# A change to a kernel

A Trainium2 kernel in Tile for eight cores. Each change is traced through the code before it is run; then its result is given, and at the end why.

## The inputs

From the reference program:

~~~python
kernel_name = 'mk_adaln_ffn_d1_seqx_r4_ca6032'
~~~

The reference program's inputs, by name, type and shape, before any split over the cores:

~~~text
x: bfloat16 [8, 512, 256]
cond_256: bfloat16 [8, 64]
L0_cond_q_right: bfloat16 [4, 64]
L0_cond_spectral_gate: bfloat16 [1, 1, 1, 64]
L0_ffn_W_in: bfloat16 [256, 256]
L0_ffn_b_in: bfloat16 [256]
L0_ffn_W_gate: bfloat16 [256, 8]
L0_ffn_b_gate: bfloat16 [8]
L0_ffn_W1: bfloat16 [8, 256, 1024]
L0_ffn_b1: bfloat16 [8, 1024]
L0_ffn_W2: bfloat16 [8, 1024, 256]
L0_ffn_b2: bfloat16 [8, 256]
L0_ffn_W_out: bfloat16 [256, 256]
L0_ffn_b_out: bfloat16 [256]
~~~

## The kernel

This version passes the check below.

~~~python
import concourse.bass as bass
import concourse.tile as tile
from concourse import mybir
BF = mybir.dt.bfloat16
F32 = mybir.dt.float32
ALU = mybir.AluOpType
ACT = mybir.ActivationFunctionType
AX = mybir.AxisListType
PSUM = bass.MemoryType.PSUM
def input_shard_spec():
    return {"x": (("core_a", "core_b", "hbm"), None, None)}
def kernel(tc, ins, outs):
    nc = tc.nc
    out = outs[0]
    ins = {k: v[:] for k, v in ins.items()}
    x = ins["x"]
    with (
        tc.sbuf_pool(name="const", bufs=1) as cp,
        tc.sbuf_pool(name="work", bufs=3) as wp,
        tc.psum_pool(name="ps", bufs=5) as pp,
        tc.psum_pool(name="acc", bufs=1) as pacc,
    ):
        condT = cp.tile([128, 8], BF, name="condT")
        qT = cp.tile([128, 4], BF, name="qT")
        gT = cp.tile([128, 1], BF, name="gT")
        with nc.allow_non_contiguous_dma("tiny transposed loads"):
            for h in range(2):
                s = slice(64 * h, 64 * h + 64)
                nc.scalar.dma_start(out=condT[s, :], in_=ins["cond_256"].rearrange("r d -> d r"))
                nc.scalar.dma_start(out=qT[s, :], in_=ins["L0_cond_q_right"].rearrange("r d -> d r"))
                nc.scalar.dma_start(out=gT[s, :], in_=ins["L0_cond_spectral_gate"].rearrange("a b c d -> d (a b c)"))
        x_sb = cp.tile([128, 4, 256], BF, name="x_sb")
        nc.sync.dma_start(out=x_sb[:], in_=x[0].rearrange("(i p) d -> p i d", p=128))
        win = cp.tile([128, 2, 256], BF, name="win")
        nc.sync.dma_start(out=win[:], in_=ins["L0_ffn_W_in"].rearrange("(k p) c -> p k c", p=128))
        wgate = cp.tile([128, 2, 8], BF, name="wgate")
        nc.sync.dma_start(out=wgate[:], in_=ins["L0_ffn_W_gate"].rearrange("(k p) c -> p k c", p=128))
        bin_ = cp.tile([128, 2], BF, name="bin_")
        with nc.allow_non_contiguous_dma("bias columns"):
            nc.sync.dma_start(out=bin_[:], in_=ins["L0_ffn_b_in"].rearrange("(k p) -> p k", p=128))
        bgate = cp.tile([1, 8], BF, name="bgate")
        nc.sync.dma_start(out=bgate[:], in_=ins["L0_ffn_b_gate"].unsqueeze(0))
        W1 = [cp.tile([128, 2, 1024], BF, name=f"w1_{e}") for e in range(8)]
        W2 = [cp.tile([128, 8, 256], BF, name=f"w2_{e}") for e in range(8)]
        b1 = cp.tile([128, 8, 8], BF, name="b1")
        b2 = cp.tile([8, 256], BF, name="b2")
        wout = cp.tile([128, 2, 256], BF, name="wout")
        bout = cp.tile([1, 256], BF, name="bout")
        with nc.allow_non_contiguous_dma("bias columns"):
            nc.gpsimd.dma_start(out=b1[:], in_=ins["L0_ffn_b1"].rearrange("e (t p) -> p e t", p=128))
        nc.gpsimd.dma_start(out=b2[:], in_=ins["L0_ffn_b2"])
        nc.gpsimd.dma_start(out=wout[:], in_=ins["L0_ffn_W_out"].rearrange("(k p) c -> p k c", p=128))
        nc.gpsimd.dma_start(out=bout[:], in_=ins["L0_ffn_b_out"].unsqueeze(0))
        for e in range(8):
            nc.sync.dma_start(out=W1[e][:], in_=ins["L0_ffn_W1"][e].rearrange("(k p) c -> p k c", p=128))
            nc.sync.dma_start(out=W2[e][:], in_=ins["L0_ffn_W2"][e].rearrange("(k p) c -> p k c", p=128))
        identf = cp.tile([128, 128], F32, name="identf")
        nc.gpsimd.memset(identf[:], 0.0)
        nc.gpsimd.affine_select(out=identf[:], in_=identf[:], pattern=[[-1, 128]], compare_op=ALU.not_equal, fill=1.0, base=0, channel_multiplier=1)
        ident = cp.tile([128, 128], BF, name="ident")
        nc.gpsimd.tensor_copy(ident[:], identf[:])
        identd = cp.tile([128, 64], F32, name="identd")
        nc.gpsimd.tensor_add(identd[:], identf[:, 0:64], identf[:, 64:128])
        ones = cp.tile([128, 128], BF, name="ones")
        nc.vector.memset(ones[:], 1.0)
        cf = cp.tile([128, 8], F32, name="cf")
        sq = cp.tile([128, 8], F32, name="sq")
        ss = cp.tile([128, 2], F32, name="ss")
        qf = cp.tile([128, 4], F32, name="qf")
        nc.vector.tensor_copy(cf[:], condT[:])
        nc.vector.tensor_copy(qf[:], qT[:])
        nc.vector.tensor_mul(sq[:], cf[:], cf[:])
        nc.vector.reduce_sum(ss[:, 0:1], sq[:], axis=AX.X)
        nc.vector.tensor_mul(sq[:, 0:4], qf[:], qf[:])
        nc.vector.reduce_sum(ss[:, 1:2], sq[:, 0:4], axis=AX.X)
        nc.vector.tensor_scalar_add(ss[:], ss[:], 1e-8)
        scl = cp.tile([128, 1], F32, name="scl")
        nc.vector.tensor_mul(scl[:], ss[:, 0:1], ss[:, 1:2])
        nc.scalar.sqrt(scl[:], scl[:])
        nc.vector.reciprocal(scl[:], scl[:])
        nc.vector.tensor_mul(scl[:], scl[:], gT[:])
        Lm = cp.tile([128, 16], F32, name="Lm")
        Rm = cp.tile([128, 16], F32, name="Rm")
        def put(eng, m, start, step, n, src, sign):
            dst = m[:, start : start + step * (n - 1) + 1 : step]
            eng.tensor_scalar_mul(dst, src.to_broadcast([128, n]) if n > 1 else src, float(sign))
        for (k, st, sp, n, sg) in [(0, 0, 5, 4, 1), (1, 4, 10, 2, 1), (1, 1, 10, 2, -1), (2, 7, 1, 2, 1), (2, 2, 11, 2, -1), (3, 9, 3, 2, 1), (3, 3, 3, 2, -1)]:
            put(nc.vector, Lm, st, sp, n, cf[:, k : k + 1], sg)
        for (k, st, sp, n, sg) in [(0, 0, 5, 4, 1), (1, 1, 13, 2, 1), (1, 4, 7, 2, -1), (2, 2, 5, 2, 1), (2, 8, 5, 2, -1), (3, 3, 6, 2, 1), (3, 6, 6, 2, -1)]:
            put(nc.vector, Rm, st, sp, n, qf[:, k : k + 1], sg)
        prod = cp.tile([128, 4, 4, 4], F32, name="prod")
        nc.vector.tensor_mul(
            prod[:],
            Lm[:].rearrange("p (i k) -> p i k", k=4).unsqueeze(2).to_broadcast([128, 4, 4, 4]),
            Rm[:].rearrange("p (k j) -> p j k", k=4).unsqueeze(1).to_broadcast([128, 4, 4, 4]),
        )
        A = cp.tile([128, 4, 4], F32, name="A")
        nc.vector.reduce_sum(A[:], prod[:], axis=AX.X)
        AA = cp.tile([128, 2, 4], F32, name="AA")
        nc.vector.tensor_scalar_mul(AA[0:64], A[0:64, 0:4:2, :], scl[0:64])
        nc.vector.tensor_scalar_mul(AA[64:128], A[64:128, 1:4:2, :], scl[64:128])
        T = cp.tile([128, 8, 64], F32, name="T")
        nc.vector.tensor_mul(
            T[:],
            identd[:].unsqueeze(1).to_broadcast([128, 8, 64]),
            AA[:].rearrange("p a b -> p (a b)").unsqueeze(2).to_broadcast([128, 8, 64]),
        )
        Tb = cp.tile([128, 8, 64], BF, name="Tb")
        nc.vector.tensor_copy(Tb[:], T[:])
        Tv = T[:].rearrange("p (k j) d -> p k (j d)", k=2)
        Tbv = Tb[:].rearrange("p (k j) d -> p k (j d)", k=2)
        xT = cp.tile([128, 2, 512], BF, name="xT")
        for k in range(2):
            pt = pp.tile([128, 512], BF, name="ps")
            for i in range(4):
                nc.tensor.transpose(pt[:, 128 * i : 128 * i + 128], x_sb[:, i, 128 * k : 128 * k + 128], ident[:])
            nc.scalar.copy(xT[:, k, :], pt[:])
        winT = cp.tile([128, 2, 256], BF, name="winT")
        pt = pp.tile([128, 512], BF, name="ps")
        for c in range(2):
            for k in range(2):
                nc.tensor.transpose(pt[:, 256 * c + 128 * k : 256 * c + 128 * k + 128], win[:, k, 128 * c : 128 * c + 128], ident[:])
        nc.scalar.copy(winT[:].rearrange("p a b -> p (a b)"), pt[:])
        pg = pp.tile([128, 2, 8], F32, name="ps")
        for k in range(2):
            for c in range(2):
                nc.tensor.matmul(pg[:, k, :], lhsT=winT[:, c, 128 * k : 128 * k + 128], rhs=wgate[:, c, :], start=(c == 0), stop=(c == 1))
        wg1 = cp.tile([128, 2, 8], F32, name="wg1")
        nc.scalar.copy(wg1[:], pg[:])
        pl = pp.tile([128, 2, 8], F32, name="ps")
        for j in range(2):
            for k in range(2):
                nc.tensor.matmul(pl[:, j, :], lhsT=Tv[:, k, 128 * j : 128 * j + 128], rhs=wg1[:, k, :], start=(k == 0), stop=(k == 1))
        wl_hi = cp.tile([128, 2, 8], BF, name="wl_hi")
        wl_lo = cp.tile([128, 2, 8], BF, name="wl_lo")
        nc.vector.tensor_copy(wl_hi[:], pl[:])
        nc.vector.tensor_sub(wl_lo[:], pl[:], wl_hi[:])
        pw = pp.tile([128, 2, 256], F32, name="ps")
        for j in range(2):
            for k in range(2):
                nc.tensor.matmul(pw[:, j, :], lhsT=Tbv[:, k, 128 * j : 128 * j + 128], rhs=win[:, k, :], start=(k == 0), stop=(k == 1))
        weff = cp.tile([128, 2, 256], BF, name="weff")
        nc.scalar.copy(weff[:], pw[:])
        binb = cp.tile([128, 2, 128], BF, name="binb")
        nc.gpsimd.tensor_copy(binb[:], bin_[:].unsqueeze(2).to_broadcast([128, 2, 128]))
        lg = pp.tile([128, 4, 8], F32, name="ps")
        for i in range(4):
            ti = slice(128 * i, 128 * i + 128)
            nc.tensor.matmul(lg[:, i, :], lhsT=ones[0:1, :], rhs=bgate[:], start=True, stop=False)
            for k in range(2):
                nc.tensor.matmul(lg[:, i, :], lhsT=binb[:, k, :], rhs=wgate[:, k, :], start=False, stop=False)
                nc.tensor.matmul(lg[:, i, :], lhsT=xT[:, k, ti], rhs=wl_hi[:, k, :], start=False, stop=False)
                nc.tensor.matmul(lg[:, i, :], lhsT=xT[:, k, ti], rhs=wl_lo[:, k, :], start=False, stop=(k == 1))
        tT = cp.tile([128, 2, 512], BF, name="tT")
        binf = cp.tile([128, 2], F32, name="binf")
        nc.vector.tensor_copy(binf[:], bin_[:])
        b1f = cp.tile([128, 8, 8], F32, name="b1f")
        nc.vector.tensor_copy(b1f[:], b1[:])
        for c in range(2):
            ph = pp.tile([128, 512], F32, name="ps")
            for k in range(2):
                nc.tensor.matmul(ph[:], lhsT=weff[:, k, 128 * c : 128 * c + 128], rhs=xT[:, k, :], start=(k == 0), stop=(k == 1))
            nc.scalar.activation(tT[:, c, :], ph[:], ACT.Identity, bias=binf[:, c : c + 1])
        lgs = cp.tile([128, 4, 8], F32, name="lgs")
        nc.vector.tensor_copy(lgs[:], lg[:])
        srt = cp.tile([128, 4, 8], F32, name="srt")
        for i in range(4):
            nc.vector.max(out=srt[:, i, :], in_=lgs[:, i, :])
        dl = cp.tile([128, 4, 8], F32, name="dl")
        nc.vector.tensor_sub(dl[:], lgs[:], srt[:, :, 0:1].to_broadcast([128, 4, 8]))
        ex = cp.tile([128, 4, 8], F32, name="ex")
        nc.scalar.activation(ex[:], dl[:], ACT.Exp)
        mask = cp.tile([128, 4, 8], F32, name="mask")
        nc.vector.tensor_tensor(mask[:], lgs[:], srt[:, :, 1:2].to_broadcast([128, 4, 8]), op=ALU.is_ge)
        nc.vector.tensor_mul(ex[:], ex[:], mask[:])
        den = cp.tile([128, 4], F32, name="den")
        nc.vector.reduce_sum(den[:], ex[:], axis=AX.X)
        nc.vector.reciprocal(den[:], den[:])
        route = cp.tile([128, 4, 8], BF, name="route")
        nc.vector.tensor_mul(route[:], ex[:], den[:].unsqueeze(2).to_broadcast([128, 4, 8]))
        pr = pp.tile([8, 512], BF, name="ps")
        for i in range(4):
            nc.tensor.transpose(pr[:, 128 * i : 128 * i + 128], route[:, i, :], ident[:])
        rT = cp.tile([8, 512], BF, name="rT")
        nc.vector.tensor_copy(rT[:], pr[:])
        moe = [pacc.tile([128, 512], F32, name=f"moe{c}") for c in range(2)]
        for c in range(2):
            nc.tensor.matmul(moe[c][:], lhsT=b2[:, 128 * c : 128 * c + 128], rhs=rT[:], start=True, stop=False)
        for e in range(8):
            pb = pp.tile([128, 512], F32, name="ps")
            rb = wp.tile([128, 4, 128], BF, name="rb")
            nc.gpsimd.tensor_copy(rb[:], route[:, :, e : e + 1].to_broadcast([128, 4, 128]))
            for i in range(4):
                nc.tensor.matmul(pb[:, 128 * i : 128 * i + 128], lhsT=rb[:, i, :], rhs=ident[:], start=True, stop=True)
            rbc = wp.tile([128, 512], BF, name="rbc")
            nc.vector.tensor_copy(rbc[:], pb[:])
            mids = []
            for t in range(8):
                pm = pp.tile([128, 512], F32, name="ps")
                for k in range(2):
                    nc.tensor.matmul(pm[:], lhsT=W1[e][:, k, 128 * t : 128 * t + 128], rhs=tT[:, k, :], start=(k == 0), stop=(k == 1))
                ma = wp.tile([128, 512], BF, name="ma")
                nc.scalar.activation(ma[:], pm[:], ACT.Relu, bias=b1f[:, e, t : t + 1])
                mid = wp.tile([128, 512], BF, name=f"mid", bufs=10)
                nc.vector.tensor_mul(mid[:], ma[:], rbc[:])
                mids.append(mid)
            for t in range(8):
                for c in range(2):
                    nc.tensor.matmul(moe[c][:], lhsT=W2[e][:, t, 128 * c : 128 * c + 128], rhs=mids[t][:], start=False, stop=(e == 7 and t == 7))
        moeT = cp.tile([128, 2, 512], BF, name="moeT")
        nc.scalar.copy(moeT[:, 0, :], moe[0][:])
        nc.vector.tensor_copy(moeT[:, 1, :], moe[1][:])
        y = cp.tile([128, 4, 256], BF, name="y")
        for i in range(4):
            po = pp.tile([128, 256], F32, name="ps")
            nc.tensor.matmul(po[:], lhsT=ones[0:1, :], rhs=bout[:], start=True, stop=False)
            for c in range(2):
                nc.tensor.matmul(po[:], lhsT=moeT[:, c, 128 * i : 128 * i + 128], rhs=wout[:, c, :], start=False, stop=(c == 1))
            nc.vector.tensor_add(y[:, i, :], po[:], x_sb[:, i, :])
        every = cp.tile([128, 8, 4, 256], BF, name="every")
        with tc.collective(replica_groups=[list(range(8))], shared_outs=[every[:]], sems=1) as cc:
            (recv,) = cc.sems
            inc = cc.remote_dma_broadcast_einops(
                every[:].rearrange("p r i d -> p r (i d)"), y[:].rearrange("p i d -> p (i d)"), remote_sem=recv, repeat="R p f -> S p R f"
            )
            cc.wait_inc(recv, inc, acquire=[every[:]])
        for r in range(8):
            nc.sync.dma_start(out=out[r].rearrange("(i p) d -> p i d", p=128), in_=every[:, r])
~~~

## The check

Each version is built for the chip and then run in the instruction-level simulator with its race detector on. The run must end, and the outputs must be finite and agree with the reference within bounds. A version can fail by a data race, a semaphore race, a deadlock, NaN or inf, wrong values, a read of memory that it has not written, or a refusal by the build. The simulator fills memory that was never written with NaN and refuses most reads of bytes that still belong to an earlier tile. Tile gives a tile its slot at its first write; tiles of one tag take their slots in the order in which the code first writes them, while other ready work may be reordered; a deadlock over slots is found when the kernel is built.

## Change 1, to the kernel above

~~~diff
--- before.py
+++ after.py
@@ -2,11 +2,18 @@
 import concourse.tile as tile
 from concourse import mybir
 BF = mybir.dt.bfloat16
+F16 = mybir.dt.float16
 F32 = mybir.dt.float32
+I32 = mybir.dt.int32
+U32 = mybir.dt.uint32
 ALU = mybir.AluOpType
 ACT = mybir.ActivationFunctionType
 AX = mybir.AxisListType
-PSUM = bass.MemoryType.PSUM
+BLK = 64
+NB = 23
+NBP = NB + 1
+NSLOT = NBP * BLK
+NG = NSLOT // 128
 def input_shard_spec():
     return {"x": (("core_a", "core_b", "hbm"), None, None)}
 def kernel(tc, ins, outs):
@@ -14,209 +21,378 @@
     out = outs[0]
     ins = {k: v[:] for k, v in ins.items()}
     x = ins["x"]
+    V, S, G, PE = nc.vector, nc.scalar, nc.gpsimd, nc.tensor
     with (
         tc.sbuf_pool(name="const", bufs=1) as cp,
         tc.sbuf_pool(name="work", bufs=3) as wp,
-        tc.psum_pool(name="ps", bufs=5) as pp,
-        tc.psum_pool(name="acc", bufs=1) as pacc,
+        tc.tile_pool(name="dram", bufs=1, space=bass.MemoryType.DRAM) as dp,
     ):
-        condT = cp.tile([128, 8], BF, name="condT")
-        qT = cp.tile([128, 4], BF, name="qT")
-        gT = cp.tile([128, 1], BF, name="gT")
+        cq = cp.tile([128, 13], BF, name="cq")
         with nc.allow_non_contiguous_dma("tiny transposed loads"):
             for h in range(2):
                 s = slice(64 * h, 64 * h + 64)
-                nc.scalar.dma_start(out=condT[s, :], in_=ins["cond_256"].rearrange("r d -> d r"))
-                nc.scalar.dma_start(out=qT[s, :], in_=ins["L0_cond_q_right"].rearrange("r d -> d r"))
-                nc.scalar.dma_start(out=gT[s, :], in_=ins["L0_cond_spectral_gate"].rearrange("a b c d -> d (a b c)"))
+                eng = nc.scalar if h else nc.sync
+                eng.dma_start(out=cq[s, 0:8], in_=ins["cond_256"].rearrange("r d -> d r"))
+                eng.dma_start(out=cq[s, 8:12], in_=ins["L0_cond_q_right"].rearrange("r d -> d r"))
+                eng.dma_start(out=cq[s, 12:13], in_=ins["L0_cond_spectral_gate"].rearrange("a b c d -> d (a b c)"))
         x_sb = cp.tile([128, 4, 256], BF, name="x_sb")
         nc.sync.dma_start(out=x_sb[:], in_=x[0].rearrange("(i p) d -> p i d", p=128))
         win = cp.tile([128, 2, 256], BF, name="win")
-        nc.sync.dma_start(out=win[:], in_=ins["L0_ffn_W_in"].rearrange("(k p) c -> p k c", p=128))
+        nc.scalar.dma_start(out=win[:], in_=ins["L0_ffn_W_in"].rearrange("(k p) c -> p k c", p=128))
         wgate = cp.tile([128, 2, 8], BF, name="wgate")
         nc.sync.dma_start(out=wgate[:], in_=ins["L0_ffn_W_gate"].rearrange("(k p) c -> p k c", p=128))
-        bin_ = cp.tile([128, 2], BF, name="bin_")
-        with nc.allow_non_contiguous_dma("bias columns"):
-            nc.sync.dma_start(out=bin_[:], in_=ins["L0_ffn_b_in"].rearrange("(k p) -> p k", p=128))
-        bgate = cp.tile([1, 8], BF, name="bgate")
-        nc.sync.dma_start(out=bgate[:], in_=ins["L0_ffn_b_gate"].unsqueeze(0))
+        rows = cp.tile([1, 264], BF, name="rows")
+        nc.scalar.dma_start(out=rows[:, 0:256], in_=ins["L0_ffn_b_in"].unsqueeze(0))
+        nc.sync.dma_start(out=rows[:, 256:264], in_=ins["L0_ffn_b_gate"].unsqueeze(0))
+        b1 = cp.tile([8, 1024], BF, name="b1")
+        b2 = cp.tile([8, 256], BF, name="b2")
+        wout = cp.tile([128, 2, 256], BF, name="wout")
+        boutb = cp.tile([128, 256], BF, name="boutb")
+        nc.scalar.dma_start(out=b1[:], in_=ins["L0_ffn_b1"])
+        nc.scalar.dma_start(out=b2[:], in_=ins["L0_ffn_b2"])
+        nc.scalar.dma_start(out=wout[:], in_=ins["L0_ffn_W_out"].rearrange("(k p) c -> p k c", p=128))
+        nc.scalar.dma_start(out=boutb[:], in_=ins["L0_ffn_b_out"].unsqueeze(0).to_broadcast([128, 256]))
         W1 = [cp.tile([128, 2, 1024], BF, name=f"w1_{e}") for e in range(8)]
         W2 = [cp.tile([128, 8, 256], BF, name=f"w2_{e}") for e in range(8)]
-        b1 = cp.tile([128, 8, 8], BF, name="b1")
-        b2 = cp.tile([8, 256], BF, name="b2")
-        wout = cp.tile([128, 2, 256], BF, name="wout")
-        bout = cp.tile([1, 256], BF, name="bout")
-        with nc.allow_non_contiguous_dma("bias columns"):
-            nc.gpsimd.dma_start(out=b1[:], in_=ins["L0_ffn_b1"].rearrange("e (t p) -> p e t", p=128))
-        nc.gpsimd.dma_start(out=b2[:], in_=ins["L0_ffn_b2"])
-        nc.gpsimd.dma_start(out=wout[:], in_=ins["L0_ffn_W_out"].rearrange("(k p) c -> p k c", p=128))
-        nc.gpsimd.dma_start(out=bout[:], in_=ins["L0_ffn_b_out"].unsqueeze(0))
-        for e in range(8):
-            nc.sync.dma_start(out=W1[e][:], in_=ins["L0_ffn_W1"][e].rearrange("(k p) c -> p k c", p=128))
-            nc.sync.dma_start(out=W2[e][:], in_=ins["L0_ffn_W2"][e].rearrange("(k p) c -> p k c", p=128))
         identf = cp.tile([128, 128], F32, name="identf")
-        nc.gpsimd.memset(identf[:], 0.0)
-        nc.gpsimd.affine_select(out=identf[:], in_=identf[:], pattern=[[-1, 128]], compare_op=ALU.not_equal, fill=1.0, base=0, channel_multiplier=1)
+        G.memset(identf[:], 0.0)
+        G.affine_select(out=identf[:], in_=identf[:], pattern=[[-1, 128]], compare_op=ALU.not_equal, fill=1.0, base=0, channel_multiplier=1)
         ident = cp.tile([128, 128], BF, name="ident")
-        nc.gpsimd.tensor_copy(ident[:], identf[:])
+        V.tensor_copy(ident[:], identf[:])
         identd = cp.tile([128, 64], F32, name="identd")
-        nc.gpsimd.tensor_add(identd[:], identf[:, 0:64], identf[:, 64:128])
+        V.tensor_add(identd[:], identf[:, 0:64], identf[:, 64:128])
         ones = cp.tile([128, 128], BF, name="ones")
-        nc.vector.memset(ones[:], 1.0)
-        cf = cp.tile([128, 8], F32, name="cf")
-        sq = cp.tile([128, 8], F32, name="sq")
-        ss = cp.tile([128, 2], F32, name="ss")
-        qf = cp.tile([128, 4], F32, name="qf")
-        nc.vector.tensor_copy(cf[:], condT[:])
-        nc.vector.tensor_copy(qf[:], qT[:])
-        nc.vector.tensor_mul(sq[:], cf[:], cf[:])
-        nc.vector.reduce_sum(ss[:, 0:1], sq[:], axis=AX.X)
-        nc.vector.tensor_mul(sq[:, 0:4], qf[:], qf[:])
-        nc.vector.reduce_sum(ss[:, 1:2], sq[:, 0:4], axis=AX.X)
-        nc.vector.tensor_scalar_add(ss[:], ss[:], 1e-8)
-        scl = cp.tile([128, 1], F32, name="scl")
-        nc.vector.tensor_mul(scl[:], ss[:, 0:1], ss[:, 1:2])
-        nc.scalar.sqrt(scl[:], scl[:])
-        nc.vector.reciprocal(scl[:], scl[:])
-        nc.vector.tensor_mul(scl[:], scl[:], gT[:])
-        Lm = cp.tile([128, 16], F32, name="Lm")
-        Rm = cp.tile([128, 16], F32, name="Rm")
-        def put(eng, m, start, step, n, src, sign):
-            dst = m[:, start : start + step * (n - 1) + 1 : step]
-            eng.tensor_scalar_mul(dst, src.to_broadcast([128, n]) if n > 1 else src, float(sign))
-        for (k, st, sp, n, sg) in [(0, 0, 5, 4, 1), (1, 4, 10, 2, 1), (1, 1, 10, 2, -1), (2, 7, 1, 2, 1), (2, 2, 11, 2, -1), (3, 9, 3, 2, 1), (3, 3, 3, 2, -1)]:
-            put(nc.vector, Lm, st, sp, n, cf[:, k : k + 1], sg)
-        for (k, st, sp, n, sg) in [(0, 0, 5, 4, 1), (1, 1, 13, 2, 1), (1, 4, 7, 2, -1), (2, 2, 5, 2, 1), (2, 8, 5, 2, -1), (3, 3, 6, 2, 1), (3, 6, 6, 2, -1)]:
-            put(nc.vector, Rm, st, sp, n, qf[:, k : k + 1], sg)
-        prod = cp.tile([128, 4, 4, 4], F32, name="prod")
-        nc.vector.tensor_mul(
-            prod[:],
-            Lm[:].rearrange("p (i k) -> p i k", k=4).unsqueeze(2).to_broadcast([128, 4, 4, 4]),
-            Rm[:].rearrange("p (k j) -> p j k", k=4).unsqueeze(1).to_broadcast([128, 4, 4, 4]),
-        )
-        A = cp.tile([128, 4, 4], F32, name="A")
-        nc.vector.reduce_sum(A[:], prod[:], axis=AX.X)
-        AA = cp.tile([128, 2, 4], F32, name="AA")
-        nc.vector.tensor_scalar_mul(AA[0:64], A[0:64, 0:4:2, :], scl[0:64])
-        nc.vector.tensor_scalar_mul(AA[64:128], A[64:128, 1:4:2, :], scl[64:128])
-        T = cp.tile([128, 8, 64], F32, name="T")
-        nc.vector.tensor_mul(
-            T[:],
-            identd[:].unsqueeze(1).to_broadcast([128, 8, 64]),
-            AA[:].rearrange("p a b -> p (a b)").unsqueeze(2).to_broadcast([128, 8, 64]),
-        )
-        Tb = cp.tile([128, 8, 64], BF, name="Tb")
-        nc.vector.tensor_copy(Tb[:], T[:])
-        Tv = T[:].rearrange("p (k j) d -> p k (j d)", k=2)
-        Tbv = Tb[:].rearrange("p (k j) d -> p k (j d)", k=2)
-        xT = cp.tile([128, 2, 512], BF, name="xT")
+        V.memset(ones[:], 1.0)
+        tri = cp.tile([128, 128], BF, name="tri")
+        G.affine_select(out=tri[:], in_=ones[:], pattern=[[1, 128]], compare_op=ALU.is_gt, fill=0.0, base=0, channel_multiplier=-1)
+        trii = cp.tile([8, 8], BF, name="trii")
+        G.affine_select(out=trii[:], in_=ones[0:8, 0:8], pattern=[[1, 8]], compare_op=ALU.is_ge, fill=0.0, base=0, channel_multiplier=-1)
+        tri64 = cp.tile([8, 8], BF, name="tri64")
+        V.tensor_scalar_mul(tri64[:], tri[0:8, 0:8], float(BLK))
+        thr = cp.tile([8, 7], F32, name="thr")
+        G.iota(thr[:], pattern=[[BLK, 7]], base=BLK, channel_multiplier=0, allow_small_or_imprecise_dtypes=True)
+        iob = cp.tile([8, NB], F32, name="iob")
+        G.iota(iob[:], pattern=[[1, NB]], base=0, channel_multiplier=0, allow_small_or_imprecise_dtypes=True)
+        cap = cp.tile([1, 8], F32, name="cap")
+        G.iota(cap[:], pattern=[[1, 8]], base=16, channel_multiplier=0, allow_small_or_imprecise_dtypes=True)
+        ios = cp.tile([128, NBP, BLK], F16, name="ios")
+        G.iota(ios[:].rearrange("p a b -> p (a b)"), pattern=[[1, NSLOT]], base=1, channel_multiplier=0, allow_small_or_imprecise_dtypes=True)
+        iot = cp.tile([128, 512], F16, name="iot")
+        G.iota(iot[:], pattern=[[1, 512]], base=0, channel_multiplier=0, allow_small_or_imprecise_dtypes=True)
+        thb = cp.tile([128, NBP], F32, name="thb")
+        G.iota(thb[:], pattern=[[BLK, NBP]], base=BLK, channel_multiplier=0, allow_small_or_imprecise_dtypes=True)
+        tw = cp.tile([128, 4, 2, 2], F32, name="tw")
         for k in range(2):
-            pt = pp.tile([128, 512], BF, name="ps")
-            for i in range(4):
-                nc.tensor.transpose(pt[:, 128 * i : 128 * i + 128], x_sb[:, i, 128 * k : 128 * k + 128], ident[:])
-            nc.scalar.copy(xT[:, k, :], pt[:])
-        winT = cp.tile([128, 2, 256], BF, name="winT")
-        pt = pp.tile([128, 512], BF, name="ps")
-        for c in range(2):
+            G.iota(tw[:, :, k, 0], pattern=[[128, 4]], base=0, channel_multiplier=1, allow_small_or_imprecise_dtypes=True)
+        ztab = cp.tile([128, NG * 2], F32, name="ztab")
+        G.memset(ztab[:], 0.0)
+        table = dp.tile([NSLOT, 2], F32, name="table")
+        G.dma_start(out=table[:].rearrange("(g p) c -> p g c", p=128), in_=ztab[:].rearrange("p (g c) -> p g c", c=2))
+        with tc.psum_pool(name="ps", bufs=1) as pp:
+            def ps(shape, dt, tag):
+                return pp.tile(shape, dt, name=tag, tag=tag)
+            cf = cp.tile([128, 13], F32, name="cf")
+            V.tensor_copy(cf[:], cq[:])
+            sq = cp.tile([128, 12], F32, name="sq")
+            ss = cp.tile([128, 2], F32, name="ss")
+            V.tensor_mul(sq[:], cf[:, 0:12], cf[:, 0:12])
+            V.reduce_sum(ss[:, 0:1], sq[:, 0:8], axis=AX.X)
+            V.reduce_sum(ss[:, 1:2], sq[:, 8:12], axis=AX.X)
+            V.tensor_scalar_add(ss[:], ss[:], 1e-8)
+            scl = cp.tile([128, 1], F32, name="scl")
+            V.tensor_mul(scl[:], ss[:, 0:1], ss[:, 1:2])
+            S.sqrt(scl[:], scl[:])
+            V.reciprocal(scl[:], scl[:])
+            V.tensor_mul(scl[:], scl[:], cf[:, 12:13])
+            Lm = cp.tile([128, 16], F32, name="Lm")
+            Rm = cp.tile([128, 16], F32, name="Rm")
+            def put(m, start, step, n, src, sign):
+                dst = m[:, start : start + step * (n - 1) + 1 : step]
+                V.tensor_scalar_mul(dst, src.to_broadcast([128, n]), float(sign))
+            for (k, st, sp, n, sg) in [(0, 0, 5, 4, 1), (1, 4, 10, 2, 1), (1, 1, 10, 2, -1), (2, 7, 1, 2, 1), (2, 2, 11, 2, -1), (3, 9, 3, 2, 1), (3, 3, 3, 2, -1)]:
+                put(Lm, st, sp, n, cf[:, k : k + 1], sg)
+            for (k, st, sp, n, sg) in [(0, 0, 5, 4, 1), (1, 1, 13, 2, 1), (1, 4, 7, 2, -1), (2, 2, 5, 2, 1), (2, 8, 5, 2, -1), (3, 3, 6, 2, 1), (3, 6, 6, 2, -1)]:
+                put(Rm, st, sp, n, cf[:, 8 + k : 9 + k], sg)
+            prod = cp.tile([128, 4, 4, 4], F32, name="prod")
+            V.tensor_mul(
+                prod[:],
+                Lm[:].rearrange("p (i k) -> p i k", k=4).unsqueeze(2).to_broadcast([128, 4, 4, 4]),
+                Rm[:].rearrange("p (k j) -> p j k", k=4).unsqueeze(1).to_broadcast([128, 4, 4, 4]),
+            )
+            A = cp.tile([128, 4, 4], F32, name="A")
+            V.reduce_sum(A[:], prod[:], axis=AX.X)
+            AA = cp.tile([128, 2, 4], F32, name="AA")
+            V.tensor_scalar_mul(AA[0:64], A[0:64, 0:4:2, :], scl[0:64])
+            V.tensor_scalar_mul(AA[64:128], A[64:128, 1:4:2, :], scl[64:128])
+            T = cp.tile([128, 8, 64], F32, name="T")
+            V.tensor_mul(
+                T[:],
+                identd[:].unsqueeze(1).to_broadcast([128, 8, 64]),
+                AA[:].rearrange("p a b -> p (a b)").unsqueeze(2).to_broadcast([128, 8, 64]),
+            )
+            Tb = cp.tile([128, 8, 64], BF, name="Tb")
+            S.copy(Tb[:], T[:])
+            Tv = T[:].rearrange("p (k j) d -> p k (j d)", k=2)
+            Tbv = Tb[:].rearrange("p (k j) d -> p k (j d)", k=2)
+            xT = cp.tile([128, 2, 512], BF, name="xT")
             for k in range(2):
-                nc.tensor.transpose(pt[:, 256 * c + 128 * k : 256 * c + 128 * k + 128], win[:, k, 128 * c : 128 * c + 128], ident[:])
-        nc.scalar.copy(winT[:].rearrange("p a b -> p (a b)"), pt[:])
-        pg = pp.tile([128, 2, 8], F32, name="ps")
-        for k in range(2):
+                pt = ps([128, 512], BF, f"a{k}")
+                for i in range(4):
+                    PE.transpose(pt[:, 128 * i : 128 * i + 128], x_sb[:, i, 128 * k : 128 * k + 128], ident[:])
+                S.copy(xT[:, k, :], pt[:])
+            winT = cp.tile([128, 2, 256], BF, name="winT")
+            pt = ps([128, 512], BF, "b0")
             for c in range(2):
-                nc.tensor.matmul(pg[:, k, :], lhsT=winT[:, c, 128 * k : 128 * k + 128], rhs=wgate[:, c, :], start=(c == 0), stop=(c == 1))
-        wg1 = cp.tile([128, 2, 8], F32, name="wg1")
-        nc.scalar.copy(wg1[:], pg[:])
-        pl = pp.tile([128, 2, 8], F32, name="ps")
-        for j in range(2):
+                for k in range(2):
+                    PE.transpose(pt[:, 256 * c + 128 * k : 256 * c + 128 * k + 128], win[:, k, 128 * c : 128 * c + 128], ident[:])
+            S.copy(winT[:].rearrange("p a b -> p (a b)"), pt[:])
+            pbi = ps([128, 2, 128], F32, "b1")
+            for c in range(2):
+                PE.matmul(pbi[:, c, :], lhsT=rows[:, 128 * c : 128 * c + 128], rhs=ones[0:1, :], start=True, stop=True)
+            binb = cp.tile([128, 2, 128], BF, name="binb")
+            S.copy(binb[:], pbi[:])
+            plb = ps([128, 8], F32, "b0")
+            PE.matmul(plb[:], lhsT=ones[0:1, :], rhs=rows[:, 256:264], start=True, stop=False)
+            for c in range(2):
+                PE.matmul(plb[:], lhsT=binb[:, c, :], rhs=wgate[:, c, :], start=False, stop=(c == 1))
+            lbias = cp.tile([128, 8], F32, name="lbias")
+            S.copy(lbias[:], plb[:])
+            pg = ps([128, 2, 8], F32, "b1")
             for k in range(2):
-                nc.tensor.matmul(pl[:, j, :], lhsT=Tv[:, k, 128 * j : 128 * j + 128], rhs=wg1[:, k, :], start=(k == 0), stop=(k == 1))
-        wl_hi = cp.tile([128, 2, 8], BF, name="wl_hi")
-        wl_lo = cp.tile([128, 2, 8], BF, name="wl_lo")
-        nc.vector.tensor_copy(wl_hi[:], pl[:])
-        nc.vector.tensor_sub(wl_lo[:], pl[:], wl_hi[:])
-        pw = pp.tile([128, 2, 256], F32, name="ps")
-        for j in range(2):
-            for k in range(2):
-                nc.tensor.matmul(pw[:, j, :], lhsT=Tbv[:, k, 128 * j : 128 * j + 128], rhs=win[:, k, :], start=(k == 0), stop=(k == 1))
-        weff = cp.tile([128, 2, 256], BF, name="weff")
-        nc.scalar.copy(weff[:], pw[:])
-        binb = cp.tile([128, 2, 128], BF, name="binb")
-        nc.gpsimd.tensor_copy(binb[:], bin_[:].unsqueeze(2).to_broadcast([128, 2, 128]))
-        lg = pp.tile([128, 4, 8], F32, name="ps")
-        for i in range(4):
-            ti = slice(128 * i, 128 * i + 128)
-            nc.tensor.matmul(lg[:, i, :], lhsT=ones[0:1, :], rhs=bgate[:], start=True, stop=False)
-            for k in range(2):
-                nc.tensor.matmul(lg[:, i, :], lhsT=binb[:, k, :], rhs=wgate[:, k, :], start=False, stop=False)
-                nc.tensor.matmul(lg[:, i, :], lhsT=xT[:, k, ti], rhs=wl_hi[:, k, :], start=False, stop=False)
-                nc.tensor.matmul(lg[:, i, :], lhsT=xT[:, k, ti], rhs=wl_lo[:, k, :], start=False, stop=(k == 1))
-        tT = cp.tile([128, 2, 512], BF, name="tT")
-        binf = cp.tile([128, 2], F32, name="binf")
-        nc.vector.tensor_copy(binf[:], bin_[:])
-        b1f = cp.tile([128, 8, 8], F32, name="b1f")
-        nc.vector.tensor_copy(b1f[:], b1[:])
-        for c in range(2):
-            ph = pp.tile([128, 512], F32, name="ps")
-            for k in range(2):
-                nc.tensor.matmul(ph[:], lhsT=weff[:, k, 128 * c : 128 * c + 128], rhs=xT[:, k, :], start=(k == 0), stop=(k == 1))
-            nc.scalar.activation(tT[:, c, :], ph[:], ACT.Identity, bias=binf[:, c : c + 1])
-        lgs = cp.tile([128, 4, 8], F32, name="lgs")
-        nc.vector.tensor_copy(lgs[:], lg[:])
-        srt = cp.tile([128, 4, 8], F32, name="srt")
-        for i in range(4):
-            nc.vector.max(out=srt[:, i, :], in_=lgs[:, i, :])
-        dl = cp.tile([128, 4, 8], F32, name="dl")
-        nc.vector.tensor_sub(dl[:], lgs[:], srt[:, :, 0:1].to_broadcast([128, 4, 8]))
-        ex = cp.tile([128, 4, 8], F32, name="ex")
-        nc.scalar.activation(ex[:], dl[:], ACT.Exp)
-        mask = cp.tile([128, 4, 8], F32, name="mask")
-        nc.vector.tensor_tensor(mask[:], lgs[:], srt[:, :, 1:2].to_broadcast([128, 4, 8]), op=ALU.is_ge)
-        nc.vector.tensor_mul(ex[:], ex[:], mask[:])
-        den = cp.tile([128, 4], F32, name="den")
-        nc.vector.reduce_sum(den[:], ex[:], axis=AX.X)
-        nc.vector.reciprocal(den[:], den[:])
-        route = cp.tile([128, 4, 8], BF, name="route")
-        nc.vector.tensor_mul(route[:], ex[:], den[:].unsqueeze(2).to_broadcast([128, 4, 8]))
-        pr = pp.tile([8, 512], BF, name="ps")
-        for i in range(4):
-            nc.tensor.transpose(pr[:, 128 * i : 128 * i + 128], route[:, i, :], ident[:])
-        rT = cp.tile([8, 512], BF, name="rT")
-        nc.vector.tensor_copy(rT[:], pr[:])
-        moe = [pacc.tile([128, 512], F32, name=f"moe{c}") for c in range(2)]
-        for c in range(2):
-            nc.tensor.matmul(moe[c][:], lhsT=b2[:, 128 * c : 128 * c + 128], rhs=rT[:], start=True, stop=False)
-        for e in range(8):
-            pb = pp.tile([128, 512], F32, name="ps")
-            rb = wp.tile([128, 4, 128], BF, name="rb")
-            nc.gpsimd.tensor_copy(rb[:], route[:, :, e : e + 1].to_broadcast([128, 4, 128]))
-            for i in range(4):
-                nc.tensor.matmul(pb[:, 128 * i : 128 * i + 128], lhsT=rb[:, i, :], rhs=ident[:], start=True, stop=True)
-            rbc = wp.tile([128, 512], BF, name="rbc")
-            nc.vector.tensor_copy(rbc[:], pb[:])
-            mids = []
+                for c in range(2):
+                    PE.matmul(pg[:, k, :], lhsT=winT[:, c, 128 * k : 128 * k + 128], rhs=wgate[:, c, :], start=(c == 0), stop=(c == 1))
+            wg1 = cp.tile([128, 2, 8], F32, name="wg1")
+            S.copy(wg1[:], pg[:])
+            pl = ps([128, 2, 8], F32, "c0")
+            for j in range(2):
+                for k in range(2):
+                    PE.matmul(pl[:, j, :], lhsT=Tv[:, k, 128 * j : 128 * j + 128], rhs=wg1[:, k, :], start=(k == 0), stop=(k == 1))
+            wl = cp.tile([128, 2, 2, 8], BF, name="wl")
+            V.tensor_copy(wl[:, 0], pl[:])
+            V.tensor_sub(wl[:, 1], pl[:], wl[:, 0])
+            lg = ps([128, 4, 8], F32, "c1")
+            for i in range(4):
+                for k in range(2):
+                    for q in range(2):
+                        PE.matmul(lg[:, i, :], lhsT=xT[:, k, 128 * i : 128 * i + 128], rhs=wl[:, q, k, :], start=(k == 0 and q == 0), stop=(k == 1 and q == 1))
+            pw = ps([128, 2, 256], F32, "c0")
+            for j in range(2):
+                for k in range(2):
+                    PE.matmul(pw[:, j, :], lhsT=Tbv[:, k, 128 * j : 128 * j + 128], rhs=win[:, k, :], start=(k == 0), stop=(k == 1))
+            weff = cp.tile([128, 2, 256], BF, name="weff")
+            S.copy(weff[:], pw[:])
+            t_sb = cp.tile([128, 4, 256], BF, name="t_sb")
+            for hf in range(2):
+                pt2 = ps([128, 2, 256], F32, f"a{hf}")
+                for ii in range(2):
+                    i = 2 * hf + ii
+                    PE.matmul(pt2[:, ii, :], lhsT=ones[0:1, :], rhs=rows[:, 0:256], start=True, stop=False)
+                    for k in range(2):
+                        PE.matmul(pt2[:, ii, :], lhsT=xT[:, k, 128 * i : 128 * i + 128], rhs=weff[:, k, :], start=False, stop=(k == 1))
+                S.copy(t_sb[:, 2 * hf : 2 * hf + 2, :], pt2[:])
+            lgs = cp.tile([128, 4, 8], F32, name="lgs")
+            V.tensor_add(lgs[:], lg[:], lbias[:].unsqueeze(1).to_broadcast([128, 4, 8]))
+            srt = cp.tile([128, 4, 8], F32, name="srt")
+            for i in range(4):
+                V.max(out=srt[:, i, :], in_=lgs[:, i, :])
+            mask = cp.tile([128, 4, 8], BF, name="mask")
+            V.tensor_tensor(mask[:], lgs[:], srt[:, :, 1:2].to_broadcast([128, 4, 8]), op=ALU.is_ge)
+            pc = ps([8, NB], F32, "b0")
+            for i in range(4):
+                PE.matmul(pc[:], lhsT=mask[:, i, :], rhs=ones[:, 0:NB], start=(i == 0), stop=(i == 3))
+            sl_ps = ps([128, 4, 8], F32, "b1")
+            PE.matmul(sl_ps[:], lhsT=tri[:], rhs=mask[:], start=True, stop=False)
+            for j in range(3):
+                PE.matmul(sl_ps[:, j + 1 : 4, :], lhsT=ones[:], rhs=mask[:, j : j + 1, :].to_broadcast([128, 3 - j, 8]), start=False, stop=False)
+            junk = cp.tile([8, 7], F32, name="junk")
+            nbf = cp.tile([8, 1], F32, name="nbf")
+            cnt = cp.tile([8, 1], F32, name="cnt")
+            V.tensor_copy(cnt[:], pc[:, 0:1])
+            V.tensor_scalar(out=junk[:], in0=thr[:], scalar1=cnt[:], scalar2=1.0, op0=ALU.is_lt, op1=ALU.add, accum_out=nbf[:])
+            nbb = cp.tile([8, 128], BF, name="nbb")
+            V.tensor_copy(nbb[:], nbf[:].to_broadcast([8, 128]))
+            PE.matmul(sl_ps[:], lhsT=nbb[:], rhs=tri64[:].unsqueeze(1).to_broadcast([8, 4, 8]), start=False, stop=True)
+            pend = ps([1, 8], F32, "c0")
+            PE.matmul(pend[:], lhsT=nbb[:, 0:1], rhs=trii[:], start=True, stop=True)
+            ends = cp.tile([1, 8], I32, name="ends")
+            V.tensor_tensor(ends[:], pend[:], cap[:], op=ALU.min)
+            sl = cp.tile([128, 4, 8], F32, name="sl")
+            V.scalar_tensor_tensor(out=sl[:], in0=sl_ps[:], scalar=1.0, in1=mask[:], op0=ALU.add, op1=ALU.mult)
+            s12 = cp.tile([128, 4, 2], F32, name="s12")
+            ssum = cp.tile([128, 4], F32, name="ssum")
+            V.reduce_max(s12[:, :, 0], sl[:], axis=AX.X)
+            V.reduce_sum(ssum[:], sl[:], axis=AX.X)
+            V.tensor_sub(s12[:, :, 1], ssum[:], s12[:, :, 0])
+            dsl = cp.tile([128, 4], F32, name="dsl")
+            V.tensor_sub(dsl[:], s12[:, :, 0], s12[:, :, 1])
+            shp = [128, NBP, 4]
+            selc = cp.tile(shp, F32, name="selc")
+            sel = cp.tile(shp, F16, name="sel")
+            V.tensor_tensor(selc[:], s12[:, :, 0].unsqueeze(1).to_broadcast(shp), thb[:].unsqueeze(2).to_broadcast(shp), op=ALU.is_le)
+            V.tensor_mul(selc[:], selc[:], dsl[:].unsqueeze(1).to_broadcast(shp))
+            V.tensor_add(sel[:], selc[:], s12[:, :, 1].unsqueeze(1).to_broadcast(shp))
+            pe_ = ps([8, NB], F32, "c1")
+            PE.matmul(pe_[:], lhsT=trii[:], rhs=nbb[:, 0:NB], start=True, stop=True)
+            base = cp.tile([8, 2], F32, name="base")
+            V.tensor_copy(base[:, 1:2], pe_[:, 0:1])
+            V.tensor_sub(base[:, 0:1], base[:, 1:2], nbf[:])
+            ge = cp.tile([8, NB], F32, name="ge")
+            oh = cp.tile([8, NB], BF, name="oh")
+            V.tensor_scalar(out=ge[:], in0=iob[:], scalar1=base[:, 0:1], scalar2=None, op0=ALU.is_ge)
+            V.scalar_tensor_tensor(out=oh[:], in0=iob[:], scalar=base[:, 1:2], in1=ge[:], op0=ALU.is_lt, op1=ALU.mult)
+            pb = ps([128, 10, NB], F32, "a0")
             for t in range(8):
-                pm = pp.tile([128, 512], F32, name="ps")
-                for k in range(2):
-                    nc.tensor.matmul(pm[:], lhsT=W1[e][:, k, 128 * t : 128 * t + 128], rhs=tT[:, k, :], start=(k == 0), stop=(k == 1))
-                ma = wp.tile([128, 512], BF, name="ma")
-                nc.scalar.activation(ma[:], pm[:], ACT.Relu, bias=b1f[:, e, t : t + 1])
-                mid = wp.tile([128, 512], BF, name=f"mid", bufs=10)
-                nc.vector.tensor_mul(mid[:], ma[:], rbc[:])
-                mids.append(mid)
-            for t in range(8):
-                for c in range(2):
-                    nc.tensor.matmul(moe[c][:], lhsT=W2[e][:, t, 128 * c : 128 * c + 128], rhs=mids[t][:], start=False, stop=(e == 7 and t == 7))
-        moeT = cp.tile([128, 2, 512], BF, name="moeT")
-        nc.scalar.copy(moeT[:, 0, :], moe[0][:])
-        nc.vector.tensor_copy(moeT[:, 1, :], moe[1][:])
+                PE.matmul(pb[:, t, :], lhsT=b1[:, 128 * t : 128 * t + 128], rhs=oh[:], start=True, stop=True)
+            for c in range(2):
+                PE.matmul(pb[:, 8 + c, :], lhsT=b2[:, 128 * c : 128 * c + 128], rhs=oh[:], start=True, stop=True)
+            bblk = cp.tile([128, 10, NB], F32, name="bblk")
+            S.copy(bblk[:], pb[:])
+            dl = cp.tile([128, 4, 8], F32, name="dl")
+            G.tensor_sub(dl[:], lgs[:], srt[:, :, 0:1].to_broadcast([128, 4, 8]))
+            ex = cp.tile([128, 4, 8], F32, name="ex")
+            S.activation(ex[:], dl[:], ACT.Exp)
+            G.tensor_mul(ex[:], ex[:], mask[:])
+            den = cp.tile([128, 4], F32, name="den")
+            V.reduce_sum(den[:], ex[:], axis=AX.X)
+            V.reciprocal(den[:], den[:])
+            w1e = cp.tile([128, 4, 8], F32, name="w1e")
+            V.tensor_tensor(w1e[:], sl[:], s12[:, :, 0:1].to_broadcast([128, 4, 8]), op=ALU.is_equal)
+            V.tensor_mul(w1e[:], w1e[:], ex[:])
+            wm = cp.tile([128, 4], F32, name="wm")
+            V.reduce_sum(wm[:], w1e[:], axis=AX.X)
+            V.tensor_mul(tw[:, :, 0, 1], wm[:], den[:])
+            V.tensor_scalar(out=tw[:, :, 1, 1], in0=tw[:, :, 0, 1], scalar1=-1.0, scalar2=1.0, op0=ALU.mult, op1=ALU.add)
+            si = [cp.tile([128, 1], U32, name=f"si{q}") for q in range(8)]
+            for i in range(4):
+                for k in range(2):
+                    V.tensor_scalar_add(si[2 * i + k][:], s12[:, i, k : k + 1], -1.0)
+            for i in range(4):
+                for k in range(2):
+                    G.indirect_dma_start(
+                        out=table[:], out_offset=bass.IndirectOffsetOnAxis(ap=si[2 * i + k][:], axis=0),
+                        in_=tw[:, i, k, :], in_offset=None,
+                    )
+            tokw = cp.tile([128, NG, 2], F32, name="tokw")
+            nc.sync.dma_start(out=tokw[:], in_=table[:].rearrange("(g p) c -> p g c", p=128))
+            xb = cp.tile([128, 4, 256], F32, name="xb")
+            G.tensor_add(xb[:], x_sb[:], boutb[:].unsqueeze(1).to_broadcast([128, 4, 256]))
+        sall = cp.tile([128, NBP, 4, BLK], BF, name="sall")
+        xs = cp.tile([128, 2, BLK], BF, name="xs")
+        mids = [cp.tile([128, 2, BLK], BF, name=f"mid{c}") for c in range(4)]
+        eo = cp.tile([128, 2, NSLOT], BF, name="eo")
+        Pm = [cp.tile([128, 512], BF, name=f"P{g}") for g in range(NG)]
+        V.memset(eo[:, :, NB * BLK :], 0.0)
+        names = ["sW%d" % e for e in range(8)] + ["sS", "sX", "sM0", "sM1", "sM2", "sM3", "pM", "pX", "pE", "sE", "sP"]
+        sem = {n: tc.alloc_semaphore(n) for n in names}
+        with tc.psum_pool(name="ffn", bufs=1) as fp:
+            pm = [fp.tile([128, 2, BLK], F32, name=f"pm{c}") for c in range(4)]
+            px = fp.tile([128, 2, BLK], F32, name="px")
+            pe2 = fp.tile([128, 2, 512], F32, name="pe2")
+            done = {(sem["sE"], NB): [eo, xs, *mids, *pm, px, pe2, sall, ios, sel, bblk, ends, t_sb], (sem["sP"], NG): [*Pm, iot, tokw]}
+            for e in range(8):
+                done[(sem[f"sW{e}"], 32)] = [W1[e], W2[e]]
+            for n, v in (("pM", 4 * NB), ("pX", NBP), ("pE", NB), ("sS", NBP), ("sX", NBP), ("sM0", NB), ("sM1", NB), ("sM2", NB), ("sM3", NB)):
+                done[(sem[n], v)] = []
+            with tc.tile_critical(name="ffn", done=done):
+                for e in range(8):
+                    nc.sync.dma_start(out=W1[e][:], in_=ins["L0_ffn_W1"][e].rearrange("(k p) c -> p k c", p=128)).then_inc(sem[f"sW{e}"], 16)
+                    nc.sync.dma_start(out=W2[e][:], in_=ins["L0_ffn_W2"][e].rearrange("(k p) c -> p k c", p=128)).then_inc(sem[f"sW{e}"], 16)
+                def make_S(b):
+                    V.tensor_tensor(
+                        sall[:, b], ios[:, b : b + 1, :].to_broadcast([128, 4, BLK]),
+                        sel[:, b, :].unsqueeze(2).to_broadcast([128, 4, BLK]), op=ALU.is_equal,
+                    ).then_inc(sem["sS"], 1)
+                def make_P(g):
+                    V.tensor_scalar(
+                        out=Pm[g][:], in0=iot[:], scalar1=tokw[:, g, 0:1], scalar2=tokw[:, g, 1:2],
+                        op0=ALU.is_equal, op1=ALU.mult,
+                    ).then_inc(sem["sP"], 1)
+                for b in range(3):
+                    make_S(b)
+                for b in range(NB):
+                    for c in (1, 3):
+                        V.wait_ge(sem["pM"], 4 * b + c + 1)
+                        for q in range(2):
+                            ii = V.tensor_scalar(
+                                out=mids[c][:, q, :], in0=pm[c][:, q, :], scalar1=bblk[:, 2 * c + q, b : b + 1], scalar2=0.0,
+                                op0=ALU.add, op1=ALU.max,
+                            )
+                        ii.then_inc(sem[f"sM{c}"], 1)
+                    if b + 3 < NBP:
+                        make_S(b + 3)
+                    if 10 <= b < 10 + NG:
+                        make_P(b - 10)
+                def evac_x(b):
+                    S.wait_ge(sem["pX"], b + 1)
+                    S.copy(xs[:], px[:]).then_inc(sem["sX"], 1)
+                def evac_e(b):
+                    S.wait_ge(sem["pE"], b + 1)
+                    for h in range(2):
+                        ii = S.activation(eo[:, h, BLK * b : BLK * b + BLK], pe2[:, h, 0:BLK], ACT.Identity, bias=bblk[:, 8 + h, b : b + 1])
+                    ii.then_inc(sem["sE"], 1)
+                evac_x(0)
+                for b in range(NB):
+                    if b:
+                        evac_e(b - 1)
+                    for c in (0, 2):
+                        S.wait_ge(sem["pM"], 4 * b + c + 1)
+                        for q in range(2):
+                            ii = S.activation(mids[c][:, q, :], pm[c][:, q, :], ACT.Relu, bias=bblk[:, 2 * c + q, b : b + 1])
+                        ii.then_inc(sem[f"sM{c}"], 1)
+                    evac_x(b + 1)
+                evac_e(NB - 1)
+                def dispatch(sv, need):
+                    first = True
+                    for h in range(2):
+                        for i in range(4):
+                            mm = PE.matmul(px[:, h, :], lhsT=t_sb[:, i, 128 * h : 128 * h + 128], rhs=sv(i), start=(i == 0), stop=(i == 3))
+                            if first:
+                                mm._wait_ge(sem["sS"], need)
+                                first = False
+                    mm.then_inc(sem["pX"], 1)
+                regs = [PE.value_load(ends[0:1, e : e + 1], min_val=1, max_val=NB) for e in range(7)]
+                dispatch(lambda i: sall[:, 0, i, :], 1)
+                for e in range(8):
+                    lo = 0 if e == 0 else regs[e - 1]
+                    hi = NB if e == 7 else regs[e]
+                    PE.wait_ge(sem[f"sW{e}"], 32)
+                    with PE.Fori(lo, hi) as b:
+                        n1 = PE.to_reg(b + 1)
+                        n2 = PE.to_reg(b + 2)
+                        for c in range(4):
+                            for q in range(2):
+                                t = 2 * c + q
+                                for k in range(2):
+                                    mm = PE.matmul(pm[c][:, q, :], lhsT=W1[e][:, k, 128 * t : 128 * t + 128], rhs=xs[:, k, :], start=(k == 0), stop=(k == 1))
+                                    if t == 0 and k == 0:
+                                        mm._wait_ge(sem["sX"], n1)
+                            mm.then_inc(sem["pM"], 1)
+                        sf = sall[:].rearrange("p b i s -> p (b i s)")
+                        dispatch(lambda i: sf[:, bass.ds(b * 256 + (256 + 64 * i), 64)], n2)
+                        for c in range(4):
+                            for q in range(2):
+                                t = 2 * c + q
+                                for h in range(2):
+                                    mm = PE.matmul(pe2[:, h, 0:BLK], lhsT=W2[e][:, t, 128 * h : 128 * h + 128], rhs=mids[c][:, q, :], start=(t == 0), stop=(t == 7))
+                                    if q == 0 and h == 0:
+                                        mm._wait_ge(sem[f"sM{c}"], n1)
+                        mm.then_inc(sem["pE"], 1)
         y = cp.tile([128, 4, 256], BF, name="y")
-        for i in range(4):
-            po = pp.tile([128, 256], F32, name="ps")
-            nc.tensor.matmul(po[:], lhsT=ones[0:1, :], rhs=bout[:], start=True, stop=False)
-            for c in range(2):
-                nc.tensor.matmul(po[:], lhsT=moeT[:, c, 128 * i : 128 * i + 128], rhs=wout[:, c, :], start=False, stop=(c == 1))
-            nc.vector.tensor_add(y[:, i, :], po[:], x_sb[:, i, :])
+        ys = [cp.tile([128, 256], BF, name=f"y{g}") for g in range(NG)]
+        with tc.psum_pool(name="post", bufs=2) as op:
+            for g in range(NG):
+                py = op.tile([128, 256], F32, name="py")
+                for h in range(2):
+                    PE.matmul(py[:], lhsT=eo[:, h, 128 * g : 128 * g + 128], rhs=wout[:, h, :], start=(h == 0), stop=(h == 1))
+                if g % 2:
+                    V.tensor_copy(ys[g][:], py[:])
+                else:
+                    S.copy(ys[g][:], py[:])
+            for i in range(4):
+                po = op.tile([128, 256], F32, name="po")
+                for g in range(NG):
+                    PE.matmul(po[:], lhsT=Pm[g][:, 128 * i : 128 * i + 128], rhs=ys[g][:], start=(g == 0), stop=(g == NG - 1))
+                V.tensor_add(y[:, i, :], po[:], xb[:, i, :])
         every = cp.tile([128, 8, 4, 256], BF, name="every")
         with tc.collective(replica_groups=[list(range(8))], shared_outs=[every[:]], sems=1) as cc:
             (recv,) = cc.sems
~~~

### Trace

1. The diff, in order.
 - Header: new dtypes; BLK=64, NB=23, NBP=24, NSLOT=1536, NG=12.
 - Loads: cond, q and gate go into one `cq[128,13]`; `rows`, row-major `b1` and `boutb` appear; W1/W2 loads move later.
 - Constants: `tri`, `trii`, `tri64`, `thr`, `iob`, `cap`, `ios`, `iot`, `thb`, `tw`, and a zeroed DRAM `table`.
 - Pool "ps": tags a0, a1, b0, b1, c0, c1 with bufs=1.
 - Router: slot numbers, `sel`, per-block biases, scatter into `table`, `tokw`.
 - Critical section: 19 semaphores, 7 PSUM banks, a register-bounded PE loop over 23 blocks.
 - Combine: `ys`, `Pm`, `po`, with 4 PSUM banks.

2. Front end. `cq[s, 0:8]`, `8:12` and `12:13` cover all 13 columns on both halves, and `cf` copies them. `put(Rm, ..., cf[:, 8 + k : 9 + k], sg)` matches the old `qf`. The bias term leaves `lg` and returns as `lbias`: `plb` sums the gate bias and `binb`·`wgate` identically on all partitions, then `V.tensor_add(lgs[:], lg[:], lbias...)`. The algebra is the same.

3. Do the bufs=1 tags lock up? Tag a0 is taken by the xT transpose, `pt2` for half 0, then `pb`; b0 by winT's `pt`, `plb`, `pc`; b1 by `pbi`, `pg`, `sl_ps`; c0 by `pl`, `pw`, `pend`; c1 by `lg`, `pe_`. Each former tile's last reader (for example `S.copy(wg1[:], pg[:])`) needs nothing from the tile that follows under its tag. `sl_ps` waits midway for `nbb`, which comes from `pc` in b0, another tag. There is no cycle.

4. Accumulation groups. `sl_ps` opens with one start over all 32 columns, so later start=False matmuls add everywhere; the Trainium skill's PSUM page says a matmul without first_mm adds where the bit is set. `pt2`, `pb`, `px` and `pm[c]` hold groups that run one after another in a bank, so clearing bits after a neighbour has finished is harmless. `pe2` interleaves h=0 and h=1, but `[128, 2, 512]` F32 puts each h in its own 2 KiB bank. No partial sum is overwritten.

5. Block counts. `thr` holds 64..448. With a count of 130, two thresholds are below it and the intent is nbf=3. The line `op0=ALU.is_lt, op1=ALU.add, accum_out=nbf[:]` with scalar2=1.0 gives 3 if op1 is the reduction and scalar2 its seed; if 1.0 were added per element, nbf would be 9. The Trainium skill does not say which, and unknown builder behaviour cannot carry a fault. Under the seeded reading the minimum is 1 and the maximum 8, which suits `min_val=1`. Totals: 1024 assignments plus at most 63 pads per nonempty expert or 64 per empty one. At least two are nonempty, so at most 1024+510=1534, giving 23 blocks. NB=23 holds. For e+1 experts the end is at most 16+e, so `cap` never cuts a valid value.

6. Slots. `tri[p,j]`=1 for j>p counts earlier tokens in a tile; `ones` with broadcast `mask` adds earlier tiles; `nbb`·`tri64` adds 64 times the blocks of earlier experts. `sl` is that plus one, masked. A token with slots 70 and 700: block 1 has threshold 128, 700 is not below it, so sel=70, inside 65..128. Block 10 covers 641..704: 700≤704, so sel=700. The two slots lie in different experts' blocks, so a single `sel` per block suffices. F16 is exact up to 1536 here. Unused slots match nothing and get zero columns.

7. Scatter. Indices are `s12 - 1`, unique within each DMA because slots are unique. `table` is wholly zeroed from `ztab` first (24 groups' values = 12×2 per partition). The zeroing, eight scatters and the `tokw` read all go through one DRAM tile, whose dependencies Tile orders. Both columns of `tw` are written: the ids by iota, weights into `tw[:, :, 0, 1]` and `tw[:, :, 1, 1]`. Column k=0 goes with the larger slot in both `si` and `wm`. An unfilled slot has weight 0, so it contributes nothing.

8. Critical section, first trip. PE: `dispatch` waits sS≥1, pX=1. S: `evac_x(0)` gives sX=1. PE block 0 waits sX≥1 and raises pM 1..4. It then dispatches block 1 (sS≥2; three S blocks are made beforehand), pX=2. S does c=0 and 2, V does c=1 and 3. Down matmuls wait each `sM{c}`≥1, then pE=1. S had `evac_x(1)` after its relus, so sX=2. The cycle moves on.

9. Overwrites across trips.
 - `xs`: rewritten after pX≥b+2, raised by a PE matmul after the up matmuls of block b; the TensorE page says matmuls complete in program order.
 - `px`: rewritten by the dispatch after PE met sX≥b+1, raised by the copy that read it.
 - `pm[c]`: rewritten in b+1, after the down part of b met every `sM{c}`≥b+1.
 - `mids[c]`: rewritten after pM≥4(b+1)+c+1, behind the down reads of b.
 - Is `pe2` unguarded? No PE wait names sE. But S runs `evac_e(b - 1)` before its c=0 relu of b; ScalarE is a strict FIFO, and the first `pe2` matmul of b waits sM0≥b+1. That closes it.

10. Does a wait on the matmul leave its weight load early? The waits guard `sall`, `xs`, `mids`, all moving operands. Stationary `t_sb` is ready beforehand, and W1/W2 follow `PE.wait_ge(sem[f"sW{e}"], 32)`, the full sum of two DMAs. An intermediate mix cannot reach 32.

11. Middle and last trips. At b=10..21 V makes P0..P11, sP=12=NG. At b=20 it makes S block 23, sS=24. At b=22 n2=24, `ds` starts at 22·256+256=5888 and ends at 6144=24·256, in bounds. pX ends at 24, matched by `evac_x(23)`. pM=92, pE=23, sE=23. All `done` values agree. Experts' ranges chain from 0 to NB, so 23 trips occur for any routing; expert 7 takes surplus blocks with zero input and zero bias.

12. After it. Group 11 reads `eo` columns 1408..1535: block 22 plus the region of `V.memset(eo[:, :, NB * BLK :], 0.0)`. No unwritten byte is read. `Pm` holds the weights, and `b2` enters through `bblk` with weights summing to one. `xb` adds x and the output bias. PSUM use is 6, 7 and 4 banks in turn. GpSimd's compute operands (such as `dl`, `ex`, `xb` and the iotas) are all SBUF. SBUF totals about 150 KiB, far below the limit.

13. Weighing. No printed line gives a certain fault. The open points are the accumulator's seed and how the critical section's entry waits are generated, neither shown. The riskiest new access is the `pe2` rewrite, closed by `mm._wait_ge(sem[f"sM{c}"], n1)` with c=0 behind `evac_e(b - 1)` on S. The forecast is a pass.

Verdict before the run: it passes the check (chance of passing: 70 in 100).

### Result

The version passed the check.

## Why change 1 passed

A near version failed with a semaphore race:

~~~text
concourse.bass_interp.WorkerRaceCondition: Worker process crashed during simulation: 1 (exit code 1), 2 (exit code 1), 3 (exit code 1), 4 (exit code 1), 5 (exit code 1), 6 (exit code 1), 7 (exit code 1), 8 (exit code 1)
Worker 1 raised bass_rust.SemaphoreRace: PE (I-2160) waits for semaphore $111 sM0 >= 1 but is not ordered after PE (I-1012) (decremented it to 0), which can make it false again: on hardware the wait may pass before that, after it, or never.
(The other workers' errors are in this exception's `raised`, and on stderr.)
~~~

From that version to this one (the hunks that bear on the fault; 2 others are left out):

~~~diff
--- before.py
+++ after.py
@@ -353,10 +348,9 @@
                             mm = PE.matmul(px[:, h, :], lhsT=t_sb[:, i, 128 * h : 128 * h + 128], rhs=sv(i), start=(i == 0), stop=(i == 3))
                             if first:
-                                mm._wait_ge(sem["sS"], 1)
-                                mm.then_inc(sem["sS"], -1)
+                                mm._wait_ge(sem["sS"], need)
                                 first = False
                     mm.then_inc(sem["pX"], 1)
                 regs = [PE.value_load(ends[0:1, e : e + 1], min_val=1, max_val=NB) for e in range(7)]
-                dispatch(lambda i: sall[:, 0, i, :])
+                dispatch(lambda i: sall[:, 0, i, :], 1)
                 for e in range(8):
                     lo = 0 if e == 0 else regs[e - 1]
@@ -364,4 +358,6 @@
                     PE.wait_ge(sem[f"sW{e}"], 32)
                     with PE.Fori(lo, hi) as b:
+                        n1 = PE.to_reg(b + 1)
+                        n2 = PE.to_reg(b + 2)
                         for c in range(4):
                             for q in range(2):
@@ -370,9 +366,8 @@
                                     mm = PE.matmul(pm[c][:, q, :], lhsT=W1[e][:, k, 128 * t : 128 * t + 128], rhs=xs[:, k, :], start=(k == 0), stop=(k == 1))
                                     if t == 0 and k == 0:
-                                        mm._wait_ge(sem["sX"], 1)
-                                        mm.then_inc(sem["sX"], -1)
+                                        mm._wait_ge(sem["sX"], n1)
                             mm.then_inc(sem["pM"], 1)
                         sf = sall[:].rearrange("p b i s -> p (b i s)")
-                        dispatch(lambda i: sf[:, bass.ds(b * 256 + (256 + 64 * i), 64)])
+                        dispatch(lambda i: sf[:, bass.ds(b * 256 + (256 + 64 * i), 64)], n2)
                         for c in range(4):
                             for q in range(2):
@@ -381,9 +376,6 @@
                                     mm = PE.matmul(pe2[:, h, 0:BLK], lhsT=W2[e][:, t, 128 * h : 128 * h + 128], rhs=mids[c][:, q, :], start=(t == 0), stop=(t == 7))
                                     if q == 0 and h == 0:
-                                        mm._wait_ge(sem[f"sM{c}"], 1)
-                                        mm.then_inc(sem[f"sM{c}"], -1)
+                                        mm._wait_ge(sem[f"sM{c}"], n1)
                         mm.then_inc(sem["pE"], 1)
-                PE.wait_ge(sem["sX"], 1)
-                PE.sem_inc(sem["sX"], -1)
         y = cp.tile([128, 4, 256], BF, name="y")
         ys = [cp.tile([128, 256], BF, name=f"y{g}") for g in range(NG)]
~~~

What broke in the near version was the hand-written semaphore protocol in the critical section. In this version its counters only rise: `mm._wait_ge(sem["sX"], n1)`, `mm._wait_ge(sem[f"sM{c}"], n1)` and `mm._wait_ge(sem["sS"], need)` compare against `b + 1` or `b + 2` (the first dispatch against 1), and no line lowers them. A condition once true stays true, so none of these waits can be made false again.

The near version waited for 1 each trip and then consumed the count with `mm.then_inc(sem[f"sM{c}"], -1)`. Its message names the pair: PE I-2160 waits for `sM0 >= 1` and is not ordered after PE I-1012, which decremented it to 0. Both are on PE, and the decrement fires at the matmul's completion, so a later PE wait could still see the old 1. The rule comes from the message: an earlier decrement that can make a wait false again must be ordered before that wait. The decrements of `sS` and, inside the loop, of `sX` had the same form; the message names only `sM0` and does not say whether theirs were ordered.

Rising counts also protect the data. `pe2` is rewritten only after `sM0` reaches b+1, and ScalarE raises that after `evac_e(b - 1)`. What the two hunks left out change is not printed, and the message does not test it.

On a chip. No chip run of this version is shown, and a pass in the simulator leaves that open.

The trace in hindsight. The forecast was right. Steps 8 to 10 decided it: they followed the rising counts and closed `xs`, `px`, `pm`, `mids` and `pe2` by named waits. They did not say why counts that never fall matter, which is the very thing the near version broke. Recounted: pX 24, pM 92, pE 23, sS 24, sP 12, last slice 5888 to 6144, slots at most 1534; all hold.

Step 7 is false in "12×2 per partition" explained as "24 groups' values": there are 12 groups, each of 2 values.

Step 12's "about 150 KiB" was given without a sum.

Step 5 rested on a guess about `accum_out`; the pass fits the seeded reading, since 9 blocks for one expert would break the counts. Step 13's doubt about entry waits is settled for the simulator only.

To carry over. Where hand-written semaphores pace a loop across engines, check whether any wait's count is also decremented, and whether that decrement is ordered before the next wait on it; counts that only rise, compared with the trip number, avoid the question.
